# A change to a kernel

A Trainium2 kernel in raw Bass. Each change is traced through the code before it is run; then its result is given, and at the end why.

## The inputs

The reference program's inputs, by name, type and shape:

~~~text
x: float32 [4, 512, 512]
fside_BxS2xS2_0: float32 [4, 512, 512]
ctx_1024: float32 [4, 512, 256]
L0_attn_rms1_w: float32 [512]
L0_attn_in_proj_w: float32 [2688, 512]
L0_attn_dt_proj_w: float32 [1024, 128]
L0_attn_dt_proj_b: float32 [1024]
L0_attn_A_log: float32 [1024, 16]
L0_attn_D_skip: float32 [1024]
L0_attn_out_proj_w: float32 [512, 1024]
L0_attn_rms2_w: float32 [512]
L0_attn_gate_w: float32 [2048, 512]
L0_attn_up_w: float32 [2048, 512]
L0_attn_down_w: float32 [512, 2048]
L0_ffn_gate_W_packed: int32 [4096, 256]
L0_ffn_gate_scales: float32 [4096, 16]
L0_ffn_up_W_packed: int32 [4096, 256]
L0_ffn_up_scales: float32 [4096, 16]
L0_ffn_down_W_packed: int32 [512, 2048]
L0_ffn_down_scales: float32 [512, 128]
~~~

## The kernel

This version passes the check below. Parts that the changes do not touch are left out, as marked.

~~~python
import concourse.bass as bass
from concourse import mybir
from contextlib import ExitStack
F32 = mybir.dt.float32
F32R = mybir.dt.float32r
BF16 = mybir.dt.bfloat16
F16 = mybir.dt.float16
I32 = mybir.dt.int32
ACT = mybir.ActivationFunctionType
ALU = mybir.AluOpType
AX = mybir.AxisListType
ds = bass.ds
P = 128
B, S, D = 4, 512, 512
T = B * S
FT = D // P
# ... lines 17 to 20 left out
MLP_PAIRS = 2048 // 256
# ... lines 22 to 29 left out
STEPS = B * CT
IN_TILES = 21
X0, B0, C0, X1, B1, C1, Z0 = 1, 2, 3, 4, 5, 6, 13
LN_USES = [0, 3, 4]
OCH = 4
OCT = CT // OCH
OW = OCT * S
CHUNKS = 4
MLP_Q = 2 * MLP_PAIRS
MLP_E = MLP_PAIRS // 2
FFN_E = FFN_PAIRS // 2
ALL_E = 2 * MLP_E + 2 * FFN_E
# ... lines 42 to 48 stand in the diff
    base, top = 16512, 229368
    offset_of = {}
    def place(name, shape, dt, at):
        size = {F32: 4, F32R: 4, I32: 4, BF16: 2, F16: 2}[dt]
        for n in shape[1:]:
            size *= n
        assert base + at + size <= top, (name, at, size, top - base)
        offset_of["end"] = at + size
        return nc.alloc_sbuf_tensor_at(name, shape, dt, offset=base + at)
    def after():
        return (offset_of["end"] + 31) // 32 * 32
    res = place("res", [P, FT, T], F32, 0)
# ... lines 61 to 64 left out
    mean_w = place("mean_w", [P, P], F32, (top - base - 3072) // 32 * 32)
# ... lines 66 to 120 left out
    xhr = [post(f"xhr{b}", [P, FT, S], F32, XH0 + 8192 * b) for b in range(B)]
    xlr = [post(f"xlr{b}", [P, FT, S], F32, XL0 + 8192 * b) for b in range(B)]
# ... lines 123 to 150 left out
    x_a = [post(f"x_a{h}", [P, FT, S], F32, XH0 + 16384 * h) for h in range(2)]
# ... lines 152 to 155 left out
    x_t4 = [post(f"x_t4{h}", [P, FT, S], F32, XL0 + 16384 * h) for h in range(2)]
# ... lines 157 to 177 left out
    with ctx:
        def sem(name):
            return ctx.enter_context(nc.semaphore(name))
        ps = ctx.enter_context(nc.psum_tensor("ps", [P, 8, S], F32))
        ps16 = ps[:, :, :].bitcast(BF16)
# ... lines 183 to 187 left out
        squared = sem("squared")
# ... lines 189 to 238 left out
        y_ready = sem("y_ready")
        y_stored = [sem(f"y_stored{s}") for s in range(2)]
        res_loaded = sem("res_loaded")
        ow_loaded = [sem(f"ow_loaded{c}") for c in range(OCH)]
        owhi_ready = sem("owhi_ready")
        owlo_ready = sem("owlo_ready")
        yz_loaded = [sem(f"yz_loaded{s}") for s in range(CHUNKS)]
        sz_ready = sem("sz_ready")
        u_ready = sem("u_ready")
        uhi_ready = sem("uhi_ready")
        ulo_ready = sem("ulo_ready")
        op_done = sem("op_done")
# ... lines 251 to 256 stand in the diff
        r_lo = sem("r_lo")
        xraw_loaded = [sem(f"xraw_loaded{s}") for s in range(2)]
        x_added = sem("x_added")
        tile_loaded = [sem(f"tile_loaded{s}") for s in range(2)]
        bits = sem("bits")
        unpacked = sem("unpacked")
        deq = sem("deq")
        w_hi = sem("w_hi")
        w_lo = sem("w_lo")
        gate_ready = sem("gate_ready")
        up_ready = sem("up_ready")
        act_done = sem("act_done")
        prod_done = sem("prod_done")
        a_hi = sem("a_hi")
        a_lo = sem("a_lo")
        down_ready = sem("down_ready")
        added = sem("added")
        stored = sem("stored")
        bg_ready = sem("bg_ready")
        act_ev = sem("act_ev")
        dve_ev = sem("dve_ev")
        w1_loaded = sem("w1_loaded")
        w2_loaded = sem("w2_loaded")
        attended = sem("attended")
        n_hi = sem("n_hi")
        n_lo = sem("n_lo")
# ... lines 283 to 289 stand in the diff
            eng.wait_ge(phase_done, 5 * k)
        def cols(b, n=S):
            return slice(b * n, (b + 1) * n)
        def flat(x):
            return x.rearrange("p a b -> p (a b)")
        def over_tiles(row, n=FT):
            return row.unsqueeze(1).broadcast_to([P, n, S])
        def step_jobs(g):
            nb, k = divmod(g + 2, CT)
            return nb, k, nb < B and k < IN_TILES // 3
        def spills(tile):
            return 0 if tile == 0 else 4 if tile in (X0, B0, X1, B1) else 1
# ... lines 302 to 314 left out
            return True, (Q - MLP_Q) // FFN_PAIRS, (Q - MLP_Q) % FFN_PAIRS
        def tile_of(T):
            E, k = divmod(T, 6)
            return (2 * E + k // 2, k % 2) if k < 4 else (2 * E + k - 4, 2)
        def prepared_at(p, off):
            T, rest = divmod(p + 12 - off, 4)
            return [T] if rest == 0 and 3 <= T < ALL_T else []
        def free_bank(V):
            return V % 5
        def load_count(T):
            return sum(16 if u < MLP_T else 144 for u in range(T % 2, T + 1, 2))
        def background(p):
# ... lines 327 to 335 stand in the diff
            return B + 64 * (b // 2) + 60 + 2 * k + b % 2
        def bank_of(g):
            return 5 + g % 3
        def ev_count(g):
            return LETTERS[:g + 1].count(LETTERS[g])
        @block.sync
        def _(sp):
            sp.dma_start(mean_w[:, :], t["mean_w"]).then_inc(loaded_consts, 16)
            for dst, name in ((ident, "ident"), (a_log, "a_log"), (rms1, "rms1"),
                              (rms2, "rms2"), (dt_bias, "dt_bias"), (d_skip, "d_skip")):
                sp.dma_start(dst[:, :], t[name]).then_inc(loaded_consts, 16)
            for b in range(B):
# ... lines 348 to 355 left out
            for b in range(B):
                sp.wait_ge(normed, b + 1)
                sp.dma_start(res_d[:, :, cols(b)], res[:, :, cols(b)]).then_inc(res_stored, 16)
# ... lines 359 to 376 left out
            def spill(job):
# ... lines 378 to 391 left out
                for dst in dsts:
                    sp.dma_start(dst, ev[:, job % 3, :]).then_inc(spilled[job % 3], 16)
# ... lines 394 to 463 left out
            for b in range(B):
                sp.dma_start(res[:, :, cols(b)], res_d[:, :, cols(b)]).then_inc(res_loaded, 16)
            def load_chunk(m):
                b, c = divmod(m, OCH)
                part = slice(OCT * c, OCT * (c + 1))
                if m >= CHUNKS:
                    if c == OCH - 1:
                        sp.wait_ge(outp_ready, FT * b)
                    else:
                        sp.wait_ge(op_done, (OCH - 1) * (b - 1) + c + 1)
                for dst, src in ((zraw, z_d), (uraw, y_d)):
                    sp.dma_start(dst[m % CHUNKS][:, :, :],
                                 src[part, :, cols(b)].rearrange("i p t -> p i t"))\
                      .then_inc(yz_loaded[m % CHUNKS], 16)
            def load_tile(T):
                Q, w = tile_of(T)
                ffn, h, q = stage(Q)
                if T >= MLP_T + 2:
                    sp.wait_ge(deq, T - MLP_T - 1)
# ... lines 483 to 500 left out
            def load_x_raw(b):
                if b >= 2:
                    sp.wait_ge(x_added, b - 1)
                else:
                    sp.wait_ge(owlo_ready, OCH)
                sp.dma_start(xraw[b % 2][:, :, :], t["x"][:, :, cols(b)]).then_inc(xraw_loaded[b % 2], 16)
            for c in range(OCH):
# ... lines 508 to 512 left out
            for m in range(OCH, OCH * B):
# ... lines 514 to 520 left out
            def load_w1(b):
                if b % 2:
                    sp.wait_ge(bg_ready, x_use(b - 1, 29) + 1)
# ... lines 524 to 526 left out
            def load_w2(b):
                if b:
                    sp.wait_ge(bg_ready, x_use(b - 1, 22) + 1)
                else:
                    sp.wait_ge(x_added, B)
                sp.dma_start(w2[:, :, :], t["w2"][b]).then_inc(w2_loaded, 16)
            for p in range(24 * ALL_E):
                for T in prepared_at(p, -7):
# ... lines 535 to 538 left out
                for h, r in background(p):
# ... lines 540 to 543 left out
                    if r == X_LEN - 1:
                        load_w1(2 * h + 1)
                    if r == X_LEN:
                        load_w2(2 * h + 1)
            for b in range(B):
                D0 = 8 * (2 * MLP_E + FFN_E * (b // 2 + 1)) - 4 + 4 * (b % 2)
                sp.wait_ge(added, D0)
                sp.dma_start(out[:, :, cols(b)], res[:, :, cols(b)]).then_inc(stored, 16)
            sp.wait_ge(stored, 16 * B)
        @block.scalar
        def _(act):
            def norm_squares(src, use):
                for b in range(B):
# ... lines 557 to 563 left out
                    act.activation(sq[:, u % 2, :, :], src[:, :, cols(b)], ACT.Square)\
                       .then_inc(squared, 1)
            def norm_roots(use):
                for b in range(B):
                    act.wait_ge(var_ready, B * use + b + 1)
                    bank = ps[:, 4 + b, :]
# ... lines 570 to 578 left out
            norm_squares(res, 1)
# ... lines 580 to 596 left out
            def take(job):
                nb, tile = divmod(job, IN_TILES)
                act.wait_ge(job_done, job + 1)
                bank = ps[:, 5 + job % 2, :]
# ... lines 601 to 608 left out
            def soft_abs(q):
# ... lines 610 to 612 left out
                act.activation(sp_abs[:, :], ps[:, 7, :], ACT.Abs, bias=dt_bias[:, q % CT:q % CT + 1])\
                   .then_inc(sp_abs_ready, 1)
            def soft_pos(q):
                if q:
                    act.wait_ge(dt_ready, q)
                act.activation(sp_pos[:, :], ps[:, 7, :], ACT.Relu, bias=dt_bias[:, q % CT:q % CT + 1])\
# ... lines 619 to 626 left out
            def soft_one(q):
                act.wait_ge(sp_exp_ready, q + 1)
                act.wait_ge(sp_pos_ready, q + 1)
                act.activation(ps[:, 7, :], sp_exp[:, :], ACT.Identity, bias=1.0)\
# ... lines 631 to 643 left out
            def decay(g, c):
# ... lines 645 to 647 left out
                act.activation(ps[:, n % 2, :], ps[:, n % 2, :], ACT.Exp,
# ... lines 649 to 681 left out
            def silu_z(m):
                b, c = divmod(m, OCH)
# ... lines 684 to 690 left out
            def w_high(T):
# ... lines 692 to 698 left out
                if T == 3:
                    act.wait_ge(op_done, (OCH - 1) * (B - 1) + 1)
                if T == 4:
                    act.wait_ge(op_done, (OCH - 1) * (B - 1) + 2)
# ... lines 703 to 706 left out
                if T >= MLP_T:
                    act.wait_ge(deq, T - MLP_T + 1)
# ... lines 709 to 713 left out
            def rstd(rs_row, g):
                act.wait_ge(bg_ready, g + 1)
                table(EXP_LN_SET)
                act.activation(rs_row, ps[:, bank_of(g), :], ACT.Ln, bias=eps_col[:, 0:1])\
# ... lines 718 to 720 left out
            def rms_step(b, k):
                if k == 0:
# ... lines 723 to 725 left out
                    act.activation(xhr[b][:, :, :], res[:, :, cols(b)], ACT.Square).then_inc(r_squared, 1)
# ... lines 727 to 730 left out
                if k == 3:
                    act.wait_ge(r_scaled, b + 1)
                    act.activation(xh[b][:, :, :], xlr[b][:, :, :], ACT.Copy).then_inc(r_hi, 1)
            for m in range(OCH * B + 1):
                if m < OCH * B:
                    silu_z(m)
                if m < OCH:
                    part = slice(OCT * m, OCT * (m + 1))
                    act.wait_ge(ow_loaded[m], 16)
                    act.activation(owhi[:, part, :], owraw[:, part, :], ACT.Copy).then_inc(owhi_ready, 1)
                if m:
                    u_high(m - 1)
                if m in (4, 5, 10):
                    w_high((4, 5, 10).index(m))
# ... lines 745 to 753 stand in the diff
                n = 512 // (kt * P)
                act.activation(dst, ps[:, bank_of(g), :].rearrange("p (a c) -> p a c", a=n), ACT.Copy)\
                   .then_inc(act_ev, 1)
            def quantize(src, side, kt, v):
                act.wait_ge(e["wscale" if side else "xscale"], v + 1)
                for j in range(FT):
                    last = act.activation(src[:, j, 0:kt * P], src[:, j, 0:kt * P], ACT.Identity,
                                          bias=round_col[:, 0:1], scale=qinv[:, side, j:j + 1])
                last.then_inc(e["wq32" if side else "xq32"], 1)
            def take_back(dst, g):
                act.wait_ge(bg_ready, g + 1)
                act.activation(dst, ps16[:, bank_of(g), :].rearrange("p (a c) -> p a c", a=2), ACT.Copy)\
                   .then_inc(act_ev, 1)
            def attend(b, t):
                h = b // 2
                if t == 2:
                    act.wait_ge(e["centred"], b + 1)
                    act.activation(x_t4[h][:, :, :], x_a[h][:, :, :], ACT.Square).then_inc(e["squared"], 1)
                if t == 4:
                    rstd(xsb[:, :], x_use(b, 1)).then_inc(e["rooted"], 1)
                if t in (6, 22):
                    lin = t // 22
                    kt = FT >> lin
                    act.wait_ge(e["ratio"], 2 * b + lin + 1)
                    act.activation(smooth[:, 1, 0:kt], smooth[:, 0, 0:kt], ACT.Sqrt).then_inc(e["root"], 1)
                if t in (9, 10):
                    for j in (2 * t - 18, 2 * t - 17):
                        take_turned(x_t4[h][:, j:j + 1, :], x_use(b, 2 + j), FT)
                if t in (11, 12):
                    for j in (2 * t - 22, 2 * t - 21):
                        take_turned(w_t4[h][:, j:j + 1, :], x_use(b, 6 + j), FT)
                if t == 12:
                    quantize(x_t4[h], 0, FT, 2 * b)
                if t == 14:
                    quantize(w_t4[h], 1, FT, 2 * b)
                if t == 16:
                    for k in range(2):
                        take_back(x_q[h][:, 2 * k:2 * k + 2, :], x_use(b, 10 + k))
                if t == 17:
                    for k in range(2):
                        take_back(w_q[h][:, 2 * k:2 * k + 2, :], x_use(b, 12 + k))
                if t == 20:
                    act.wait_ge(dve_ev, ev_count(x_use(b, 16)))
                    act.activation(sil[:, :, :], ga[h][:, 0:2, :], ACT.Silu).then_inc(e["silu"], 1)
                if t == 25:
                    for k in range(2):
                        take_turned(x_t2[h][:, 2 * k:2 * k + 2, :], x_use(b, 19 + k), 2)
                if t == 26:
                    for k in range(2):
                        take_turned(w_t2[h][:, 2 * k:2 * k + 2, :], x_use(b, 21 + k), 2)
                if t == 27:
                    quantize(x_t2[h], 0, 2, 2 * b + 1)
                if t == 28:
                    quantize(w_t2[h], 1, 2, 2 * b + 1)
                if t == 30:
                    take_back(x_q[h][:, 0:2, :], x_use(b, 23))
                if t == 31:
                    take_back(w_q[h][:, 0:2, :], x_use(b, 24))
            def norm_step(b, t):
                if t == 2:
                    act.wait_ge(e["n_centred"], b + 1)
                    act.activation(xhr[b][:, :, :], xlr[b][:, :, :], ACT.Square).then_inc(e["n_squared"], 1)
                if t == 5:
                    rstd(rs_n[b % 2][:, :], n_use(b, 1)).then_inc(e["n_rooted"], 1)
                if t == 7:
                    act.wait_ge(e["n_scaled"], b + 1)
                    act.activation(xh[b][:, :, :], xlr[b][:, :, :], ACT.Copy).then_inc(n_hi, 1)
            for p in range(24 * ALL_E):
                E, i = divmod(p, 24)
                ffn, h, q = stage(2 * E)
                if i % 2 == 1 and i < 16:
                    U = 8 * E + i // 2
                    act.wait_ge(gate_ready, U + 1)
                    if U >= 2:
                        act.wait_ge(a_lo, U - 1)
                    act.activation(act_o[U % 2][:, :], ps[:, free_bank(24 * E + i - 1), :],
                                   ACT.Gelu_apprx_tanh if ffn else ACT.Silu).then_inc(act_done, 1)
                if i % 2 == 0 and 2 <= i <= 16:
                    n = i // 2 - 1
                    act.wait_ge(prod_done, 8 * E + n + 1)
                    act.activation(ahi[n // 2][:, cols(n % 2)], act_o[n % 2][:, :], ACT.Copy)\
                       .then_inc(a_hi, 1)
                for T in prepared_at(p, 0):
                    w_high(T)
# ... lines 838 to 852 stand in the diff
            def soft_sum(q):
                pool.wait_ge(sp_log_ready, q + 1)
                pool.wait_ge(sp_rest_ready, q + 1)
                pool.tensor_tensor(sp_log[:, :], sp_log[:, :], sp_rest[:, :], ALU.subtract)\
                    .then_inc(sp_sum_ready, 1)
            def soft_dt(q):
                pool.wait_ge(sp_sum_ready, q + 1)
                pool.wait_ge(sp_pos_ready, q + 1)
                if q:
                    pool.wait_ge(dl_ready, q)
                    pool.wait_ge(v_ready, q)
                pool.tensor_tensor(dt_t[:, :], sp_log[:, :], sp_pos[:, :], ALU.add)\
# ... lines 865 to 889 left out
            for g in range(-1, STEPS):
                for c in range(NST):
                    if g >= 0:
                        read_out(g, c)
                    if g + 1 < STEPS:
                        if c == 0:
                            soft_sum(g + 1)
                        if c == 1:
                            soft_dt(g + 1)
                        if c == 2:
                            dt_x(g + 1)
                        if c == 6:
                            dt_low(g + 1)
# ... lines 903 to 921 stand in the diff
                count = [0]
                def link(ins):
                    count[0] = count[0] + 1
                    ins.then_inc(steps, 1)
                    dve.wait_ge(steps, start + count[0])
                link.count = count
                return link
            dve.memset(eps_col[:, :], LN_EPS).then_inc(consts_ready, 1)
            dve.memset(round_col[:, :], ROUND).then_inc(consts_ready, 1)
            def centre(src, use):
                for b in range(B):
                    dve.wait_ge(mean_ready, B * LN_USES.index(use) + b + 1)
                    dve.tensor_tensor(xin[:, :, cols(b)], src[:, :, cols(b)],
                                      over_tiles(ps[:, b, :]), ALU.subtract).then_inc(centred, 1)
# ... lines 936 to 945 left out
            def rms_scale(weight, use, split):
                for b in range(B):
                    rstd(use, b)
                    for f in range(FT):
                        last = dve.scalar_tensor_tensor(
                            out=xin[:, f, cols(b)], in0=res[:, f, cols(b)],
                            scalar=weight[:, f:f + 1], in1=rs[:, cols(b)],
                            op0=ALU.mult, op1=ALU.mult)
                    last.then_inc(scaled, 1)
# ... lines 955 to 958 left out
            for b in range(B):
                rstd(0, b)
                dve.tensor_tensor(res[:, :, cols(b)], xin[:, :, cols(b)],
# ... lines 962 to 981 left out
            def dt_split(nb):
                dve.wait_ge(dthi_ready, nb + 1)
                dve.tensor_tensor(dtlo[:, :], ps[:, 5 + (IN_TILES * nb) % 2, :],
                                  dthi[:, :].bitcast(F32), ALU.subtract).then_inc(dtlo_ready, 1)
            def soft_rest(q):
# ... lines 987 to 989 left out
                dve.scalar_tensor_tensor(out=sp_rest[:, :], in0=ps[:, 7, :], scalar=-1.0,
                                         in1=sp_exp[:, :], op0=ALU.add, op1=ALU.subtract)\
                   .then_inc(sp_rest_ready, 1)
            def make_drive(g, c):
# ... lines 994 to 999 left out
                dve.tensor_tensor(drive[:, n % DRING, :], ps[:, 2 + n % 2, :], b_t[:, g % 2, :],
                                  ALU.mult).then_inc(drive_ready, 1)
            def scan(g, c):
# ... lines 1003 to 1007 left out
                dve.tensor_tensor_scan(state[:, n % SRING, :], ps[:, n % 2, :],
                                       drive[:, n % DRING, :], 0.0, ALU.mult, ALU.add)\
                   .then_inc(scan_done, 1)
            def skip_y(q):
# ... lines 1012 to 1016 left out
                dve.scalar_tensor_tensor(out=y_t[:, q % 2, :], in0=x_t[:, q % 3, :],
                                         scalar=d_skip[:, i:i + 1], in1=ps[:, 4, :],
                                         op0=ALU.mult, op1=ALU.add).then_inc(y_ready, 1)
# ... lines 1020 to 1050 left out
            def add_out(b):
                if b == 0:
                    dve.wait_ge(res_loaded, 16 * B)
                for f in range(FT):
                    dve.wait_ge(outp_ready, FT * b + f + 1)
                    dve.tensor_tensor(res[:, f, cols(b)], res[:, f, cols(b)], ps[:, f, :], ALU.add)\
                       .then_inc(outp_added, 1)
            def w_low(T):
                dve.wait_ge(w_hi, T + 1)
                hi = ghi[T % WRING][:, :].bitcast(F32)
                if T >= MLP_T:
# ... lines 1062 to 1066 left out
            def rms_scale(b):
                dve.wait_ge(r_rooted, b + 1)
                for f in range(FT):
                    last = dve.scalar_tensor_tensor(
                        out=xlr[b][:, f, :], in0=res[:, f, cols(b)], scalar=rms2[:, f:f + 1],
                        in1=rs_r[b % 2][:, :], op0=ALU.mult, op1=ALU.mult)
                last.then_inc(r_scaled, 1)
            def split_low(b, hi_done, lo_done):
                dve.wait_ge(hi_done, b + 1)
                dve.tensor_tensor(xl[b][:, :, :], xlr[b][:, :, :], xh[b][:, :, :].bitcast(F32),
                                  ALU.subtract).then_inc(lo_done, 1)
            for m in range(OCH * B + 2):
                if m < OCH * B:
                    gate_u(m)
                if m < OCH:
                    part = slice(OCT * m, OCT * (m + 1))
                    dve.wait_ge(owhi_ready, m + 1)
                    dve.tensor_tensor(owlo[:, part, :], owraw[:, part, :],
                                      owhi[:, part, :].bitcast(F32), ALU.subtract)\
                       .then_inc(owlo_ready, 1)
                if 1 <= m <= OCH * B:
                    u_low(m - 1)
                if m in (5, 6, 11):
                    w_low((5, 6, 11).index(m))
# ... lines 1091 to 1099 stand in the diff
                k = T - MLP_T
                word = packed[T % 2][:, :]
                dve.wait_ge(tile_loaded[T % 2], load_count(T))
                def field(dst, src, mask, shift):
                    return dve.tensor_scalar(dst, src, mask, shift, ALU.bitwise_and,
                                             ALU.logical_shift_left)
                bit = linked(bits, 3 * k)
                bit(dve.tensor_scalar(bits_a[:, :], word, 12, None, ALU.logical_shift_left))
                bit(dve.tensor_tensor(bits_a[:, :], bits_a[:, :], word, ALU.bitwise_or))
                field(bits_b[:, :], bits_a[:, :], 0x00080008, 12)
                bit(field(bits_a[:, :], bits_a[:, :], 0x00070007, 9))
                dve.tensor_tensor(word, bits_a[:, :], bits_b[:, :], ALU.bitwise_or).then_inc(unpacked, 1)
            def reduce_scale(b, lin, side, src, kt):
                link(dve.tensor_reduce(amax[:, side, :], src[:, :, 0:kt * P], AX.X, ALU.max,
# ... lines 1114 to 1118 left out
            def scale_row(b):
                for j in range(FT):
                    last = dve.tensor_scalar(diag[:, j, :], ident[:, :], qscale[:, 0, j:j + 1], float(D),
                                             ALU.mult, ALU.mult)
                last.then_inc(e["diag"], 1)
            def clip(src, dst, side, kt, v):
                dve.wait_ge(e["wq32" if side else "xq32"], v + 1)
                n = kt * P
                link(dve.tensor_scalar(src[:, :, 0:n], src[:, :, 0:n], ROUND, QMAX,
                                       ALU.subtract, ALU.min))
                dve.tensor_scalar(dst[:, :, 0:n], src[:, :, 0:n], -QMAX, None, ALU.max)\
                   .then_inc(e["wq16" if side else "xq16"], 1)
            def take_row(g):
                dve.wait_ge(bg_ready, g + 1)
                link(dve.tensor_copy(xsb[:, :], ps[:, bank_of(g), :]))
                dve.sem_inc(dve_ev, 1)
            def take_product(h, g, o):
                dve.wait_ge(bg_ready, g + 1)
                return dve.scalar_tensor_tensor(out=ga[h][:, o, :], in0=ps[:, bank_of(g), :],
# ... lines 1138 to 1144 left out
            def smooth_both(v, kt, x_src, x_dst, w_src, w_dst):
# ... lines 1146 to 1148 left out
                for f in range(kt):
                    last = dve.tensor_scalar(x_dst[:, f, :], x_src[:, f, :], smooth[:, 2, f:f + 1], None,
                                             ALU.mult)
                last.then_inc(e["xs"], 1)
                for f in range(kt):
                    last = dve.tensor_scalar(w_dst[:, f, :], w_src[:, f, :], smooth[:, 1, f:f + 1], None,
                                             ALU.mult)
                last.then_inc(e["ws"], 1)
            def attend(b, t):
                h = b // 2
                if t == 1:
                    g = x_use(b, 0)
                    dve.wait_ge(bg_ready, g + 1)
                    dve.wait_ge(x_added, B)
                    dve.tensor_tensor(x_a[h][:, :, :], res[:, :, cols(b)], over_tiles(ps[:, bank_of(g), :]),
# ... lines 1164 to 1170 left out
                if t == 5:
                    dve.wait_ge(e["rooted"], b + 1)
                    link(dve.tensor_tensor(x_a[h][:, :, :], x_a[h][:, :, :], over_tiles(xsb[:, :]),
                                           ALU.mult))
                    link(dve.tensor_reduce(amax[:, 0, :], x_a[h][:, :, :], AX.X, ALU.max,
                                           apply_absolute_value=True))
                    smoothing_ratio(2 * b, FT)
                if t == 7:
                    smooth_both(2 * b, FT, x_a[h], x_a[h], x_w[h], x_w[h])
                if t == 11:
                    dve.wait_ge(act_ev, ev_count(x_use(b, 5)))
                    reduce_scale(b, 0, 0, x_t4[h], FT)
                if t == 13:
# ... lines 1184 to 1186 left out
                    clip(x_t4[h], qbf, 0, FT, 2 * b)
# ... lines 1188 to 1223 left out
                if t == 35:
                    dve.wait_ge(dve_ev, ev_count(x_use(b, 29)))
                    dve.tensor_tensor(res[:, :, cols(b)], res[:, :, cols(b)], ga[h][:, :, :], ALU.add)\
                       .then_inc(attended, 1)
            def norm_step(b, t):
                if t == 1:
                    g = n_use(b, 0)
                    dve.wait_ge(bg_ready, g + 1)
                    dve.wait_ge(attended, 2 * (b // 2) + 2)
                    dve.tensor_tensor(xlr[b][:, :, :], res[:, :, cols(b)], over_tiles(ps[:, bank_of(g), :]),
                                      ALU.subtract).then_inc(e["n_centred"], 1)
                    dve.wait_ge(e["n_centred"], b + 1)
                    dve.sem_inc(dve_ev, 1)
                if t == 6:
                    dve.wait_ge(e["n_rooted"], b + 1)
                    dve.tensor_tensor(xlr[b][:, :, :], xlr[b][:, :, :], over_tiles(rs_n[b % 2][:, :]),
                                      ALU.mult).then_inc(e["n_scaled"], 1)
                if t == 8:
                    split_low(b, n_hi, n_lo)
            def add_down(E, k):
# ... lines 1244 to 1247 left out
                if not ffn and q == 0 and f == 0:
                    dve.wait_ge(x_added, b + 1)
                dve.tensor_tensor(res[:, f, cols(b)], res[:, f, cols(b)],
                                  ps[:, free_bank(24 * E + 16 + k), :], ALU.add).then_inc(added, 1)
            for p in range(24 * ALL_E + 1):
# ... lines 1253 to 1255 left out
                if E == ALL_E:
                    break
                if i % 2 == 0 and 2 <= i <= 16:
# ... lines 1259 to 1262 left out
                    dve.tensor_tensor(act_o[n % 2][:, :], act_o[n % 2][:, :],
                                      ps[:, free_bank(24 * E + 2 * n + 1), :], ALU.mult)\
                       .then_inc(prod_done, 1)
                if i % 2 == 1 and 3 <= i <= 17:
                    n = i // 2 - 1
                    U = 8 * E + n
                    dve.wait_ge(a_hi, U + 1)
                    dve.tensor_tensor(alo[n // 2][:, cols(n % 2)], act_o[n % 2][:, :],
                                      ahi[n // 2][:, cols(n % 2)].bitcast(F32), ALU.subtract)\
                       .then_inc(a_lo, 1)
                if i >= 17:
                    add_down(E, i - 17)
                for T in prepared_at(p, -2):
                    if T >= MLP_T:
                        unpack(T)
# ... lines 1278 to 1292 stand in the diff
                for f in range(FT):
                    last = pe.matmul(ps[:, bank, :], mean_w[:, :], src(b, f),
                                     start=(f == 0), stop=(f == FT - 1))
                last.then_inc(done, 1)
            def squares_mean(use):
                for b in range(B):
                    u = B * use + b
                    pe.wait_ge(squared, u + 1)
                    mean_of(lambda b, f: sq[:, u % 2, f, :], b, 4 + b, var_ready)
            pe.wait_ge(loaded_consts, 16 * 7)
            for b in range(B):
                pe.wait_ge(x_loaded[b], 16)
# ... lines 1305 to 1308 left out
            def three_pass(out_, pairs_, start=True, stop=True):
                n = len(pairs_)
                for k, (w_h, w_l, x_h, x_l) in enumerate(pairs_):
                    pe.matmul(out_, w_h, x_h, start=(start and k == 0), stop=False)
                    pe.matmul(out_, w_h, x_l, start=False, stop=False)
                    last = pe.matmul(out_, w_l, x_h, start=False, stop=(stop and k == n - 1))
                return last
            pe.wait_ge(sel_ready, 1)
            pe.wait_ge(dwlo_ready, 1)
            def project(job, f):
# ... lines 1319 to 1330 left out
                mm = three_pass(ps[:, 5 + job % 2, :], [(whi[s][:, f, :], wlo[s][:, f, :],
# ... lines 1332 to 1335 left out
            def dt_project(q):
# ... lines 1337 to 1340 left out
                three_pass(ps[:, 7, :], [(dwhi[:, at], dwlo[:, at], dthi[:, :], dtlo[:, :])])\
                    .then_inc(dtp_ready, 1)
            def spread(pack, bank, c, done):
                j, m = c % 4, c // 4
                pe.matmul(ps[:, bank, :], sel[:, 4 * (j % 2) + m, :], pack[j // 2][:, :],
                          start=True, stop=True).then_inc(done, 1)
            def gather_four(g, m):
# ... lines 1348 to 1351 left out
                for j in range(4):
                    last = pe.matmul(ps[32 * j:32 * j + 32, 4, :], gather[:, m, :],
                                     read[:, (n + j) % RRING, :], start=(m == 0), stop=(m == 3))
                last.then_inc(gathered, 1)
# ... lines 1356 to 1386 left out
                            gather_four(g - 1, c // 4 + 2)
            gather_four(STEPS - 1, 2)
            gather_four(STEPS - 1, 3)
            phase_end(pe, 2)
            def out_project(m, f):
                c = m % OCH
                w = slice(f * P, (f + 1) * P)
                s = m % CHUNKS
                return three_pass(ps[:, f, :], [(owhi[:, OCT * c + k, w], owlo[:, OCT * c + k, w],
                                                 uhi[s][:, k, :], ulo[s][:, k, :]) for k in range(OCT)],
                                  start=(c == 0), stop=(c == OCH - 1))
            def bg_bank(g):
# ... lines 1399 to 1413 stand in the diff
                    pe.wait_ge(owlo_ready, m + 1)
                for f in range(FT):
                    if m >= OCH and m % OCH == 0:
                        pe.wait_ge(outp_added, FT * (m // OCH - 1) + f + 1)
                    last = out_project(m, f)
                    if m % OCH == OCH - 1:
                        last.then_inc(outp_ready, 1)
# ... lines 1421 to 1427 stand in the diff
                at = 0
                for j in js:
                    for k in range(kt):
                        last = pe.transpose(ps[:, bank, at:at + P], src[:, k, j * P:(j + 1) * P],
                                            ident[:, :])
                        at += P
                last.then_inc(bg_ready, 1)
            def turn_back(g, src, ks):
                bank = bg_bank(g)
                at = 0
                for k in ks:
                    for j in range(FT):
                        last = pe.transpose(ps16[:, bank, at:at + P], src[:, j, k * P:(k + 1) * P],
                                            ident16[:, :])
                        at += P
                last.then_inc(bg_ready, 1)
            def row(g, v):
                pe.wait_ge(e["diag"], v + 1)
                bank = bg_bank(g)
                for j in range(FT):
                    last = pe.matmul(ps[:, bank, j * P:(j + 1) * P], mean_w[:, :], diag[:, j, :],
                                     start=True, stop=True)
                last.then_inc(bg_ready, 1)
            def product(g, h, kt, o):
                bank = bg_bank(g)
                for k in range(kt):
                    last = pe.matmul(ps[:, bank, :], w_q[h][:, k, o * P:(o + 1) * P], x_q[h][:, k, :],
                                     start=(k == 0), stop=(k == kt - 1))
                last.then_inc(bg_ready, 1)
# ... lines 1457 to 1469 stand in the diff
                        turn(x_use(b, 2 + j), x_a[h], FT, (j,))
                if t in (10, 11):
                    pe.wait_ge(e["ws"], 2 * b + 1)
                    for j in (2 * t - 20, 2 * t - 19):
                        turn(x_use(b, 6 + j), x_w[h], FT, (j,))
                if t == 15:
                    pe.wait_ge(e["xq16"], 2 * b + 1)
                    for k in range(2):
                        turn_back(x_use(b, 10 + k), qbf, (2 * k, 2 * k + 1))
                if t == 16:
                    pe.wait_ge(e["wq16"], 2 * b + 1)
                    for k in range(2):
# ... lines 1482 to 1494 left out
                    for k in range(2):
                        turn(x_use(b, 21 + k), w2, 2, (2 * k, 2 * k + 1))
                if t == 29:
                    pe.wait_ge(e["xq16"], 2 * b + 2)
                    turn_back(x_use(b, 23), qbf, (0, 1))
                if t == 30:
                    pe.wait_ge(e["wq16"], 2 * b + 2)
                    turn_back(x_use(b, 24), wqbf, (0, 1))
                    row(x_use(b, 25), 2 * b + 1)
                if t in (32, 33):
                    pe.wait_ge(act_ev, ev_count(x_use(b, 24)))
                    for o in (2 * t - 64, 2 * t - 63):
# ... lines 1507 to 1519 stand in the diff
                    if i >= 16:
                        pe.wait_ge(added, 8 * E + i - 15)
                    elif i % 2:
                        pe.wait_ge(prod_done, 8 * E + i // 2 + 1)
                    else:
                        pe.wait_ge(act_done, 8 * E + i // 2 + 1)
                return ps[:, free_bank(V), :]
            for p in range(24 * ALL_E):
                E, i = divmod(p, 24)
                ffn, h, q = stage(2 * E)
                if i == 0 and q == 0:
                    pe.wait_ge(n_lo if ffn else r_lo, 2 * h + 2)
# ... lines 1532 to 1541 left out
                        (ghi[T % WRING][:, 256 * f + at:256 * f + at + P],
                         glo[T % WRING][:, 256 * f + at:256 * f + at + P],
                         xh[b][:, f, :], xl[b][:, f, :]) for f in range(FT)])\
                        .then_inc(up_ready if w else gate_ready, 1)
                else:
                    bb, f = divmod(i - 16, 4)
                    if i == 16:
                        pe.wait_ge(w_lo, 6 * E + 6)
                    if f == 0:
                        pe.wait_ge(a_lo, 8 * E + 7 + bb)
                    d = [((6 * E + 4 + j // 2) % WRING, D * (j % 2) + P * f) for j in range(4)]
                    three_pass(bank_taken(p), [
                        (ghi[s][:, at:at + P], glo[s][:, at:at + P],
# ... lines 1555 to 1567 stand in the diff
    from concourse import mybir as mb
    from concourse.bass_utils import run_bass_kernel_spmd as run
    a = {k: np.asarray(v) for k, v in inputs.items()}
    def features(m):
        m = m.reshape((2, P, 2) + m.shape[1:])
        m = m.transpose((1, 2, 0) + tuple(range(3, m.ndim)))
        return m.reshape((P, 4) + m.shape[3:])
    def by_out(m):
        f = features(m)
        return f.transpose(2, 1, 0).reshape(m.shape[1], 512)
    def channels(m):
        n = m.reshape((CT, 8, 4, 4) + m.shape[1:])
        return n.transpose((0, 3, 2, 1) + tuple(range(4, n.ndim))).reshape(m.shape)
# ... lines 1581 to 1609 left out
    f32["mean_w"] = np.full((P, P), 1.0 / D, np.float32)
# ... lines 1611 to 1629 left out
~~~

## The check

Each version is built for the chip and then run in the instruction-level simulator with its race detector on. The run must end, and the outputs must be finite and agree with the reference within bounds. A version can fail by a data race, a semaphore race, a deadlock, NaN or inf, wrong values, a read of memory that it has not written, or a refusal by the build. The simulator fills memory that was never written with NaN and refuses most reads of bytes that still belong to an earlier tile.

## Change 1, to the kernel above

~~~diff
--- before.py
+++ after.py
@@ -42,7 +42,7 @@
 MLP_T = 3 * MLP_Q
 ALL_T = 6 * ALL_E
 WRING = 5
-X_LEN = 35
+X_LEN = 37
 X_START, X_STRIDE = (12 * MLP_PAIRS + 1, 12 * MLP_Q + 2), (1, 2)
 LETTERS = "A" * B + 2 * (2 * ("DA" + "A" * 12 + "D" * 5 + "A" * 6 + "D" * 5) + "DDAA")
 def build(nc, t, out):
@@ -251,6 +251,8 @@
         outp_ready = sem("outp_ready")
         outp_added = sem("outp_added")
         r_squared = sem("r_squared")
+        pairs_summed = sem("pairs_summed")
+        r_summed = sem("r_summed")
         r_rooted = sem("r_rooted")
         r_scaled = sem("r_scaled")
         r_hi = sem("r_hi")
@@ -283,7 +285,7 @@
         e = {n: sem(f"e_{n}") for n in (
             "chain", "centred", "squared", "rooted", "ratio", "root", "xs", "ws", "xscale", "wscale",
             "xq32", "wq32", "xq16", "wq16", "diag", "silu", "n_centred", "n_squared", "n_rooted",
-            "n_scaled")}
+            "n_scaled", "x_summed", "n_summed")}
         block = ctx.enter_context(nc.Block())
         def phase_end(eng, k):
             eng.drain().then_inc(phase_done, 1)
@@ -327,9 +329,13 @@
             steps = []
             for h in range(2):
                 r, off = divmod(p - X_START[h], X_STRIDE[h])
-                if off == 0 and 0 <= r < 2 * X_LEN + 14:
+                if off == 0 and 0 <= r < 2 * X_LEN + 16:
                     steps.append((h, r))
             return steps
+        def x_step(r):
+            return r - 2 if r >= 5 else r - 1 if r in (1, 2, 3) else -1
+        def n_step(r):
+            return r - 1 if r != 4 else -1
         def x_use(b, k):
             return B + 64 * (b // 2) + 30 * (b % 2) + k
         def n_use(b, k):
@@ -745,9 +751,9 @@
                 for b in range(2):
                     if m == OCH * b + 6:
                         rms_step(b, 0)
-                    if m == OCH * b + 8:
+                    if m == OCH * b + 9:
                         rms_step(b, 2)
-                    if m == OCH * b + 9:
+                    if m == OCH * b + 10:
                         rms_step(b, 3)
             def take_turned(dst, g, kt):
                 act.wait_ge(bg_ready, g + 1)
@@ -838,15 +844,15 @@
                 for b in (2, 3):
                     if p == 12 * (b - 2):
                         rms_step(b, 0)
-                    if p == 12 * (b - 2) + 4:
+                    if p == 12 * (b - 2) + 5:
                         rms_step(b, 2)
-                    if p == 12 * (b - 2) + 8:
+                    if p == 12 * (b - 2) + 9:
                         rms_step(b, 3)
                 for h, r in background(p):
                     for bb in range(2):
-                        attend(2 * h + bb, r - X_LEN * bb)
+                        attend(2 * h + bb, x_step(r - X_LEN * bb))
                     for bb in range(2):
-                        norm_step(2 * h + bb, r - 2 * X_LEN - 2 - bb)
+                        norm_step(2 * h + bb, n_step(r - 2 * X_LEN - 2 - bb))
         @block.gpsimd
         def _(pool):
             phase_end(pool, 1)
@@ -903,19 +909,65 @@
                         if c == 8:
                             v_low(g + 1)
             phase_end(pool, 2)
-            for b in range(B):
+            def add_input(b):
                 pool.wait_ge(r_scaled, b + 1)
                 pool.wait_ge(r_squared, b + 1)
                 pool.wait_ge(xraw_loaded[b % 2], 16 * (b // 2 + 1))
                 pool.tensor_tensor(res[:, :, cols(b)], res[:, :, cols(b)], xraw[b % 2][:, :, :],
                                    ALU.add).then_inc(x_added, 1)
-            for T in range(MLP_T, ALL_T):
+            pair_done = [0]
+            def sum_tiles(dst, src, signal):
+                pair_done[0] += 1
+                pool.tensor_tensor(dst[:, 0:2, :], src[:, 0:2, :], src[:, 2:4, :], ALU.add)\
+                    .then_inc(pairs_summed, 1)
+                pool.wait_ge(pairs_summed, pair_done[0])
+                pool.tensor_tensor(dst[:, 0, :], dst[:, 0, :], dst[:, 1, :], ALU.add).then_inc(signal, 1)
+            def rms_sum(b):
+                pool.wait_ge(r_squared, b + 1)
+                sum_tiles(xhr[b], xhr[b], r_summed)
+            def dequantize(T):
                 pool.wait_ge(unpacked, T - MLP_T + 1)
                 pool.wait_ge(w_lo, T)
                 codes = packed[T % 2][:, :].bitcast(F16).rearrange("p (n h) -> p h n", h=2)
                 scale = scales[T % 2][:, :].unsqueeze(1).broadcast_to([P, 2, 512])
                 pool.tensor_tensor(wdeq[:, :].rearrange("p (h n) -> p h n", h=2), codes, scale,
                                    ALU.mult).then_inc(deq, 1)
+            def attend_sum(b, r):
+                h = b // 2
+                if r == 0:
+                    pool.wait_ge(x_added, B)
+                    pool.wait_ge(added, 8 * MLP_E * (h + 1) - 4 + 4 * (b % 2))
+                    if b % 2:
+                        pool.wait_ge(bg_ready, x_use(b - 1, 29) + 1)
+                    sum_tiles(x_a[h], res[:, :, cols(b)], e["x_summed"])
+                if r == 4:
+                    pool.wait_ge(e["squared"], b + 1)
+                    sum_tiles(x_t4[h], x_t4[h], e["x_summed"])
+            def norm_sum(b, r):
+                if r == 0:
+                    pool.wait_ge(attended, 2 * (b // 2) + 2)
+                    sum_tiles(xlr[b], res[:, :, cols(b)], e["n_summed"])
+                if r == 4:
+                    pool.wait_ge(e["n_squared"], b + 1)
+                    sum_tiles(xhr[b], xhr[b], e["n_summed"])
+            rms_sum(0)
+            rms_sum(1)
+            add_input(0)
+            add_input(1)
+            for p in range(24 * ALL_E):
+                for b in (2, 3):
+                    if p == 12 * (b - 2) + 1:
+                        rms_sum(b)
+                    if p == 12 * (b - 2) + 28:
+                        add_input(b)
+                for T in prepared_at(p, -1):
+                    if T >= MLP_T:
+                        dequantize(T)
+                for h, r in background(p):
+                    for bb in range(2):
+                        attend_sum(2 * h + bb, r - X_LEN * bb)
+                    for bb in range(2):
+                        norm_sum(2 * h + bb, r - 2 * X_LEN - 2 - bb)
         @block.vector
         def _(dve):
             def linked(steps, start=0):
@@ -1091,9 +1143,9 @@
                 if m % OCH == 1 and m > OCH:
                     add_out(m // OCH - 1)
                 for b in range(2):
-                    if m == OCH * b + 9:
+                    if m == OCH * b + 10:
                         rms_scale(b)
-                    if m == OCH * b + 10:
+                    if m == OCH * b + 11:
                         split_low(b, r_hi, r_lo)
             link = linked(e["chain"])
             def unpack(T):
@@ -1278,15 +1330,15 @@
                 for T in prepared_at(p, 1):
                     w_low(T)
                 for b in (2, 3):
-                    if p == 12 * (b - 2) + 6:
+                    if p == 12 * (b - 2) + 7:
                         rms_scale(b)
-                    if p == 12 * (b - 2) + 10:
+                    if p == 12 * (b - 2) + 11:
                         split_low(b, r_hi, r_lo)
                 for h, r in background(p):
                     for bb in range(2):
-                        attend(2 * h + bb, r - X_LEN * bb)
+                        attend(2 * h + bb, x_step(r - X_LEN * bb))
                     for bb in range(2):
-                        norm_step(2 * h + bb, r - 2 * X_LEN - 2 - bb)
+                        norm_step(2 * h + bb, n_step(r - 2 * X_LEN - 2 - bb))
         @block.tensor
         def _(pe):
             def mean_of(src, b, bank, done):
@@ -1399,15 +1451,13 @@
                 if g >= 3:
                     pe.wait_ge(act_ev if LETTERS[g - 3] == "A" else dve_ev, ev_count(g - 3))
                 return bank_of(g)
-            def mean(g, src):
-                for f in range(FT):
-                    last = pe.matmul(ps[:, bank_of(g), :], mean_w[:, :], src(f), start=(f == 0),
-                                     stop=(f == FT - 1))
-                last.then_inc(bg_ready, 1)
+            def mean(g, summed):
+                pe.matmul(ps[:, bank_of(g), :], mean_w[:, :], summed[:, 0, :], start=True, stop=True)\
+                    .then_inc(bg_ready, 1)
             def rms_var(b):
-                pe.wait_ge(r_squared, b + 1)
+                pe.wait_ge(r_summed, b + 1)
                 bg_bank(b)
-                mean(b, lambda f: xhr[b][:, f, :])
+                mean(b, xhr[b])
             for m in range(OCH * B):
                 pe.wait_ge(ulo_ready, m + 1)
                 if m < OCH:
@@ -1421,7 +1471,7 @@
                     elif f == FT - 1:
                         last.then_inc(op_done, 1)
                 for b in range(2):
-                    if m == OCH * b + 7:
+                    if m == OCH * b + 8:
                         rms_var(b)
             def turn(g, src, kt, js):
                 bank = bg_bank(g)
@@ -1457,13 +1507,13 @@
             def attend(b, t):
                 h = b // 2
                 if t == 0:
-                    pe.wait_ge(added, 8 * MLP_E * (h + 1) - 4 + 4 * (b % 2))
+                    pe.wait_ge(e["x_summed"], 2 * b + 1)
                     bg_bank(x_use(b, 0))
-                    mean(x_use(b, 0), lambda f: res[:, f, cols(b)])
+                    mean(x_use(b, 0), x_a[h])
                 if t == 3:
-                    pe.wait_ge(e["squared"], b + 1)
+                    pe.wait_ge(e["x_summed"], 2 * b + 2)
                     bg_bank(x_use(b, 1))
-                    mean(x_use(b, 1), lambda f: x_t4[h][:, f, :])
+                    mean(x_use(b, 1), x_t4[h])
                 if t in (8, 9):
                     pe.wait_ge(e["xs"], 2 * b + 1)
                     for j in (2 * t - 16, 2 * t - 15):
@@ -1507,13 +1557,13 @@
                         product(x_use(b, 26 + o), h, 2, o)
             def norm_step(b, t):
                 if t == 0:
-                    pe.wait_ge(attended, b + 1)
+                    pe.wait_ge(e["n_summed"], n_use(b, 0) - n_use(2 * (b // 2), 0) + 4 * (b // 2) + 1)
                     bg_bank(n_use(b, 0))
-                    mean(n_use(b, 0), lambda f: res[:, f, cols(b)])
+                    mean(n_use(b, 0), xlr[b])
                 if t == 4:
-                    pe.wait_ge(e["n_squared"], b + 1)
+                    pe.wait_ge(e["n_summed"], n_use(b, 1) - n_use(2 * (b // 2), 0) + 4 * (b // 2) + 1)
                     bg_bank(n_use(b, 1))
-                    mean(n_use(b, 1), lambda f: xhr[b][:, f, :])
+                    mean(n_use(b, 1), xhr[b])
             def bank_taken(V):
                 if V >= 5:
                     E, i = divmod(V - 5, 24)
@@ -1555,13 +1605,13 @@
                          ahi[j][:, cols(bb)], alo[j][:, cols(bb)]) for j, (s, at) in enumerate(d)])\
                         .then_inc(down_ready, 1)
                 for b in (2, 3):
-                    if p == 12 * (b - 2) + 2:
+                    if p == 12 * (b - 2) + 3:
                         rms_var(b)
                 for h_, r in background(p):
                     for bb in range(2):
-                        attend(2 * h_ + bb, r - X_LEN * bb)
+                        attend(2 * h_ + bb, x_step(r - X_LEN * bb))
                     for bb in range(2):
-                        norm_step(2 * h_ + bb, r - 2 * X_LEN - 2 - bb)
+                        norm_step(2 * h_ + bb, n_step(r - 2 * X_LEN - 2 - bb))
 def kernel(**inputs):
     import numpy as np
     import concourse.bacc as bacc
~~~

### Trace

1. Hunks in order.
 - X_LEN goes 35→37.
 - Semaphores `pairs_summed`, `r_summed`, `x_summed`, `n_summed` are added.
 - The `background` range grows to 2*X_LEN+16 = 90; `x_step` and `n_step` map slots.
 - ACT rms steps 2 and 3 move one trip later, in the m loop and in the p loop.
 - Pool's tail becomes a p loop with `rms_sum`, `add_input`, `dequantize`, `attend_sum`, `norm_sum`. It touches xhr, xlr, x_a, x_t4 and res.
 - DVE rms steps move one later, and its attend and norm steps use mapped slots.
 - PE `mean` becomes one matmul on tile 0, its waits become summed semaphores, and `rms_var` moves one later.

2. Slot maps. `x_step`: r=1,2,3→0,1,2; r=0,4→-1; r=5→3; r=37→35. Every t from 0 to 35 occurs once. `n_step`: 1,2,3→0,1,2; 4→-1; 5→4; 9→8. Only t=3 is lost, and no printed norm branch uses it.

3. Does the range hold the last step? Odd b, t=8 needs r = 74+2+1+9 = 86 < 90. For h=0 that is p=97+86=183, before PE's `n_lo` wait at p=192. For h=1 it is p=194+172=366. FFN h=1 starts at 192+24*FFN_E. The old split_low for h=1 ended at r=70+2+1+8=81, p=356, so FFN_E=4 (p=288) would already have hung; with a power of two the start is 384 or later. The line defining FFN_PAIRS is left out, but 366 fits.

4. Values. `sum_tiles` forms tiles 0+2 and 1+3, then their sum in tile 0. FT is 4, and mean_w holds 1/512 everywhere, so one matmul with start and stop both true gives the mean. The second Pool op reads the first's output behind `pool.wait_ge(pairs_summed, pair_done[0])`. The in-place form reads and writes identical element positions. All operands are SBUF fp32, legal for GpSimd; no PSUM operand appears.

5. Counts of `x_summed`. Pool runs b=0 r=0 →1, r=4 →2, then b=1 at slot 37 →3, slot 41 →4. PE waits 2b+1 and 2b+2: 1,2,3,4, and 5 to 8 for h=1. Match.

6. Counts of `n_summed`. Pool order is even r=0, odd r=0, even r=4, odd r=4. With LETTERS "DDAA" and the printed `60 + 2 * k + b % 2`, PE waits 1,2 for k=0 and 3,4 for k=1; b=2,3 wait 5,6,7,8. The different order from `x_summed` is handled.

7. rms for b=0,1. ACT squares at m=6,10; PE at m=8,12; ACT root at 9,13; DVE scale at 10,14; ACT copy at 10,14; DVE split at 11,15. Trip 10: ACT does silu_z, u_high(9), w_high(2), then waits r_scaled 1. DVE trip 10 needs only those earlier ACT items and the root from ACT trip 9, so no cycle. PE trip 8 needs ulo 9 from DVE trip 9, fed by ACT's u_high(8), which stands before ACT's root in trip 9. DVE's range of 18 and ACT's of 17 cover 15 and 14.

8. Pool places `rms_sum(1)` before `add_input(0)`. x_added 1 therefore now waits for r_squared 2, at ACT trip 10. SP's `load_x_raw(2)` waits x_added 1. Its call site is left out; x_added 1 already needed DVE trip 9 before, so the call had to follow chunk 9 and it now must follow chunk 10. That narrow risk cannot be settled from the printed lines.

9. rms for b=2,3: ACT p=0, Pool 1, PE 3, ACT 5, DVE 7, ACT 9, DVE 11; b=3 is 12 later. `add_input` stands at Pool p=28 and 40, with nothing blocking before it except its own sums. `load_w2(0)` waits x_added 4, which needs r_scaled 4 at DVE p=19 against 18 before; w_low falls at p=17 and 21, so no further tile is needed.

10. `dequantize(T)`: p=4T-13, T=48 at 179. unpack is at 178, w_low(47) at 177, w_high(48) at 180. The nearest norm sum on Pool is p=178 (odd, r=4), needing ACT p=177. Every wait points to a smaller p. The waits `unpacked` and `w_lo` are kept.

11. First Pool write of x_a[h]: those bytes were xh[2h], read by PE gate/up matmuls. `added` ≥ 28 (h=0) follows the last E's first four down products; PE matmuls finish in program order, so the gate/up reads are over. It comes from DVE p=92, before 97; for h=1, 60 at p=188 and 64 at p=192. Batch b's residual is also complete at those counts, and x_added ≥ 4 orders Pool's own additions.

12. Second Pool write of x_a[h], for odd b at slot 37. It is guarded by `bg_ready` ≥ x_use(b-1,29)+1. PE's transposes of x_a, and DVE's earlier writes, precede that. DVE step 35 of b-1 reads ga[h] in the same slot. Could ga[h] share bytes with x_a[h]? Pool's write is not ordered behind that read, and ga's placement is left out. `load_w1` uses the same count-29 guard for a per-h buffer, which suits the quantized operands x_q and w_q lying in the x_a/x_w area and ga elsewhere. No printed line shows an overlap.

13. x_t4 sum at r=4: waits `squared` b+1; PE waits x_summed 2b+2; ACT's later take_turned into x_t4 follows bg_ready of later uses. Closed. DVE's overwrite of x_a at t=1 follows bg_ready of use 0, hence PE's read and Pool's writes.

14. norm: Pool writes xlr[b] after attended ≥ 2h+2, so both batches' work over XL is finished. PE's dropped wait on `attended` is carried by n_summed. DVE's write of xlr waits bg_ready. xhr is summed after n_squared, and ACT's xh write waits n_scaled, which follows PE's read.

15. Banks: bg uses keep g order, 0 to 29 even, 30 to 59 odd, then 60 to 63 per h; the `g - 3` evacuation waits remain. SP's w1 and w2 triggers follow X_LEN to 36 and 37, matching mapped t=34 and 35. Four more semaphores are added; the total cannot be formed from the printed lines.

16. Weighing: no printed fault. The riskiest new access is Pool's write of x_a for odd b, closed by the bg_ready count 29 for every visible reader. The remaining doubts are ga's address (would be B) and SP's raw-x call site (would be D). A pass is forecast.

Verdict before the run: it passes the check (chance of passing: 73 in 100).

### Result

The version passed the check. It also gave the right result on a Trainium2 chip.

## Why change 1 passed

A near version deadlocked:

~~~text
DeadlockException: Deadlock detected!
simulate(): machine quiescent with 11 timeline(s) still parked — deadlock:
  Core 0: DVE waits for PE, PE waits for PL, PL waits for SP, SP waits for DVE.
  Core 0: DVE is stuck at I-13143 (EventSemaphore, just before kernel.py:1302): down_ready (Sem215) is 0 and must be >= 1. PE I-20940 (Matmult, kernel.py:1366) would add 1, but comes 14 instructions after I-20924, where PE is stuck; 191 more instructions would add to it.
  Core 0: PE is stuck at I-20924 (EventSemaphore, just before kernel.py:1455): r_summed (Sem194) is 3 and must be >= 4. PL I-8640 (TensorTensor, kernel.py:924) would add 1, but comes 2 instructions after I-8636, where PL is stuck.
[cut]
~~~

From that version to this one:

~~~diff
--- before.py
+++ after.py
@@ -959,5 +959,5 @@
                     if p == 12 * (b - 2) + 1:
                         rms_sum(b)
-                    if p == 12 * (b - 2) + 8:
+                    if p == 12 * (b - 2) + 28:
                         add_input(b)
                 for T in prepared_at(p, -1):
~~~

The easiest place to break is Pool's queue order around `add_input(2)`. It waits for `xraw_loaded[0]` to reach 32, an SP transfer, and every later Pool sum stands behind it.

In the near version `add_input(2)` stands at p=8, ahead of `rms_sum(3)` at p=13. The message says `r_summed` is 3 and must be 4. That is PE's `rms_var(3)` at p=15, ahead of the first down matmuls at p=16. DVE waits for `down_ready` 1 at p=17. SP waits for DVE and Pool waits for SP, which closes the ring. With `r_summed` at 3, Pool has finished `rms_sum(2)` and stands in `add_input(2)`, whose only wait on an SP signal is the one on `xraw_loaded`. The SP wait on DVE is not named, and its lines are left out.

The passing line `if p == 12 * (b - 2) + 28` puts `add_input` at p=28 and p=40, behind both `rms_sum(2)` and `rms_sum(3)`. PE can then pass p=15 and DVE can advance, so SP is released. The printed compute waits allow the later additions there: the first MLP half waits only for `x_added` 1 and 2, given before the loop, and `attend_sum` at p=97 wants 4. SP's `load_w2(0)` also wants 4; its call site is left out, and the pass shows that it does not block.

The rule, that a queue does not pass its own blocked wait, comes from the code and the message.

The trace in hindsight. The forecast was right, but the real risk was not closed. Step 9 placed `rms_sum` at p=1 and 13 and `add_input` at p=28 and 40, the decisive order, yet never asked what an earlier `add_input(2)` would block.

Step 9 is false in "nothing blocking before it except its own sums": `add_input(0)` and `add_input(1)` stand before the loop, and `add_input(2)` with its raw-x wait stands before `add_input(3)`.

Step 8 rested on SP's unseen call site and step 12 on ga's unseen address. The pass settles both for this version: no deadlock and no race arose. Step 3's FFN start at 384 or later was an inference from an unprinted line.

To carry over. When a reduction is moved onto an engine's queue that also holds a wait for a DMA load, check that no sum needed by the matmul engine stands behind that wait, if the load is itself released by progress that needs the sum.
